# A change to a kernel

A Trainium2 kernel in raw Bass. Each change is traced through the code before it is run; then its result is given, and at the end why.

## The inputs

From the reference program:

~~~python
kernel_name = 'mk_macaron_d2_jaxref_r8_f7df9a'
~~~

The reference program's inputs, by name, type and shape:

~~~text
L0_attn_x: float32 [2, 1024, 256]
L0_attn_ln1_g: float32 [256]
L0_attn_ln1_b: float32 [256]
L0_attn_ln2_g: float32 [256]
L0_attn_ln2_b: float32 [256]
L0_attn_tm_decay: float32 [256]
L0_attn_tm_first: float32 [256]
L0_attn_tm_mk: float32 [1, 1, 256]
L0_attn_tm_mv: float32 [1, 1, 256]
L0_attn_tm_mr: float32 [1, 1, 256]
L0_attn_Wk: float32 [256, 256]
L0_attn_Wv: float32 [256, 256]
L0_attn_Wr: float32 [256, 256]
L0_attn_Wo: float32 [256, 256]
L0_attn_cm_mk: float32 [1, 1, 256]
L0_attn_cm_mr: float32 [1, 1, 256]
L0_attn_Wkey: float32 [1024, 256]
L0_attn_Wval: float32 [256, 1024]
L0_attn_Wcr: float32 [256, 256]
L0_ffn_gate_w: float32 [256, 8]
L0_ffn_w_gate: float32 [8, 256, 176]
L0_ffn_w_up: float32 [8, 256, 176]
L0_ffn_w_down: float32 [8, 176, 256]
L0_ffn_sw_gate: float32 [256, 352]
L0_ffn_sw_up: float32 [256, 352]
L0_ffn_sw_down: float32 [352, 256]
L1_attn_W_in: float32 [768, 256]
L1_attn_b_in: float32 [768]
L1_attn_W_out: float32 [256, 256]
L1_attn_b_out: float32 [256]
L1_ffn_gate_w: float32 [256, 32]
L1_ffn_wg: float32 [32, 256, 96]
L1_ffn_wu: float32 [32, 256, 96]
L1_ffn_wd: float32 [32, 96, 256]
L1_ffn_sg: float32 [256, 192]
L1_ffn_su: float32 [256, 192]
L1_ffn_sd: float32 [192, 256]
~~~

## The kernel

This version passes the check below. Parts that the changes do not touch are left out, as marked.

~~~python
import math
from contextlib import ExitStack
import concourse.bass as bass
from concourse import mybir
F32 = mybir.dt.float32
F32R = mybir.dt.float32r
I32 = mybir.dt.int32
ACT = mybir.ActivationFunctionType
ALU = mybir.AluOpType
AX = mybir.AxisListType
P = 128
D = 256
KD = D // P
BATCH, SEQ = 2, 1024
NTOK = BATCH * SEQ
BT = 512
NB = NTOK // BT
NT = BT // P
TT = NTOK // P
ST = SEQ // P
# ... lines 21 to 28 left out
        self.E, self.K, self.H, self.parts = experts, top, width, parts
# ... lines 30 to 35 left out
        self.NG = NT * top
        self.early = [min(self.PAIRS, (top * (t + 1) + experts) // 2) for t in range(TT)]
LY = [Layer(8, 2, 176, 2), Layer(32, 6, 96, 1)]
LAYER = [LY[0], LY[0], LY[1], LY[1]]
PAIR0 = [0, LY[0].PAIRS, 2 * LY[0].PAIRS, 2 * LY[0].PAIRS + LY[1].PAIRS]
GATHER0 = [0, NB * LY[0].NG, 2 * NB * LY[0].NG, 2 * NB * LY[0].NG + NB * LY[1].NG]
SH0, SH1 = 3, 2
CW0 = 3 * D
H1 = LY[1].H
EWS = 4 * H1 + D
HID = 8
SQW = KD * D
# ... lines 48 to 55 left out
        self.i, self.kind, self.f, self.b, self.c, self.bank, self.group = i, kind, f, b, c, bank, group
        self.first, self.last = c == 0, c == n - 1
        self.prods = prods
        self.H = H1 if kind == "s1" else P
def chunk_table():
    table, runs, group, prods = [], {}, [0], [0]
    def add(key, kind, f, b, n, banks):
        first = len(table)
# ... lines 64 to 82 left out
CH, RUN = chunk_table()
# ... lines 84 to 89 left out
def program(nc, x_in, w0s, w0e, wsq, wa0, w1, wsh1, win, wout, gate0, gate1, vecs, rope, bcol, brow, ident_in, tri_in, cvec_in, xd, yd, out):
    place = [32 * -(-nc.sbuf_base // 32)]
    def sb(name, shape, dt, at=None):
        size = 4
        for n in shape[1:]:
            size *= n
        if at is None:
            at = place[0]
            place[0] += 32 * -(-size // 32)
        return nc.alloc_sbuf_tensor_at(name, shape, dt, offset=at)
    def area(at):
        upto = [at]
        def inside(name, shape, dt):
            n = 4 * math.prod(shape[1:])
            at = upto[0]
            upto[0] += 32 * -(-n // 32)
            return sb(name, shape, dt, at)
        return inside, upto
    with ExitStack() as ctx:
# ... lines 109 to 112 left out
        ones = one[:, 0:1].broadcast_to([P, P])
# ... lines 114 to 116 left out
        graw = [sb("graw0", [P, KD, 8], F32), sb("graw1", [P, KD, 32], F32)]
# ... lines 118 to 124 left out
        mask = sb("mask", [P, NT, 32], F32R)
# ... lines 126 to 145 left out
        XT = sb("XT", [P, TT, D], F32)
        xnt = sb("xnt", [P, TT, D], F32)
# ... lines 148 to 150 left out
        WH = sb("WH", [P, HID * 2 * SQW], F32R)
# ... lines 152 to 155 left out
        tb_at = place[0]
# ... lines 157 to 166 left out
        inside, upto = area(r2_at + NB * 4 * KD * BT * 2)
# ... lines 168 to 170 left out
        inside, upto = area(s_at)
# ... lines 172 to 175 left out
        inside, upto = area(r2_at)
        XA = inside("XA", [P, 2, NT, D], F32)
# ... lines 178 to 185 left out
        XH, XP = {}, {}
        for b in range(NB):
            XH[0, b] = sb(f"XH0_{b}", [P, 2, KD, BT], F32R, r2_at + b * 8192)
            XP[b] = sb(f"XP{b}", [P, KD, BT], F32, r2_at + b * 8192 + 4096)
        inside, upto = area(r1_at)
        OPC = [inside(f"OPC{i}", [P, 2, KD, BT], F32R) for i in range(2)]
        XH[1, 0] = inside("XH1_0", [P, 2, KD, BT], F32R)
        XH[1, 1] = inside("XH1_1", [P, 2, KD, BT], F32R)
        assert upto[0] <= tb_at
        XH[1, 2] = sb("XH1_2", [P, 2, KD, BT], F32R, kw_at)
        XH[1, 3] = sb("XH1_3", [P, 2, KD, BT], F32R, r2_at)
# ... lines 197 to 205 stand in the diff
        COS = inside("COS", [P, SEQ], F32)
        SIN = inside("SIN", [P, SEQ], F32)
        WOUT = inside("WOUT", [P, KD, D], F32)
        WSH = inside("WSH", [P, KD, D], F32)
        BCOL = inside("BCOL", [P, 8], F32)
        BROW = inside("BROW", [P, D], F32)
        XF = inside("XF", [P, 2, KD, BT], F32)
        assert upto[0] <= tb_at
        qt_at = upto[0]
        QT = inside("QT", [P, 2, KD, BT], F32)
        KB = inside("KB", [P, 2, KD, BT], F32)
        SQ = inside("SQ", [P, KD, BT], F32)
        TA = inside("TA", [P, BT], F32)
        TB = inside("TB", [P, BT], F32)
        RN = inside("RN", [P, NT], F32)
        X32 = inside("X32", [P, KD, BT], F32)
        assert upto[0] <= tb_end, (upto[0], tb_end)
        inside, upto = area(r1_at)
# ... lines 224 to 234 stand in the diff
        def halves(ch):
            if ch.kind == "s0":
                at = lambda part, a, n: W0S[:, (2 * ch.c + part) * CW0 + a:(2 * ch.c + part) * CW0 + a + n]
                return ([[at(p, k * P, P) for p in range(2)] for k in range(KD)],
                        [[at(p, D + k * P, P) for p in range(2)] for k in range(KD)],
                        [at(p, 2 * D, D) for p in range(2)])
            if ch.kind == "s1":
                at = lambda part, a, n, h=P: WS1[0:h, (2 * ch.c + part) * EWS + a:(2 * ch.c + part) * EWS + a + n]
# ... lines 243 to 245 left out
            at = lambda part, a, n: WH[:, (2 * ch.c + part) * SQW + a:(2 * ch.c + part) * SQW + a + n]
# ... lines 247 to 252 left out
        def tiles_of(b):
            return slice(b * NT, (b + 1) * NT)
        consts_in, consts_ready, raw_in = sem("consts_in"), sem("consts_ready"), sem("raw_in")
        x_landed = [sem(f"x_landed{b}") for b in range(NB)]
        raw_landed = [sem(f"raw_landed{i}") for i in range(SH0)]
        wa_in, x_split = sem("wa_in"), sem("x_split")
        hi_split, w_ready = sem("hi_split"), sem("w_ready")
        w0e_in, wsq_in, w1_in, sh1_in, att_in = sem("w0e_in"), sem("wsq_in"), sem("w1_in"), sem("sh1_in"), sem("att_in")
# ... lines 261 to 263 left out
        g_used, out_sent, dv = sem("g_used"), sem("out_sent"), sem("dv")
        class NormSems:
            def __init__(self, name):
                self.var, self.inv, self.scale = sem(name + "_var"), sem(name + "_inv"), sem(name + "_scale")
                self.rows, self.turned = sem(name + "_rows"), sem(name + "_turned")
                self.hi, self.lo = sem(name + "_hi"), sem(name + "_lo")
        F_NORM = [NormSems(f"nf{f}") for f in range(4)]
        T1_NORM, T2_NORM, AT_NORM = NormSems("nt1"), NormSems("nt2"), NormSems("nat")
        class RouteSems:
            def __init__(self):
                self.logits = sem("rt_logits")
                self.zed = sem("rt_zed")
                self.score = sem("rt_score")
                self.mask = sem("rt_mask")
# ... lines 278 to 352 left out
        RT, CK, TL, A0, A1 = RouteSems(), ChunkSems(), TileSems(), Mix0Sems(), AttnSems()
        pieces = [(w0s[c], W0S, 2 * c * CW0, CW0) for c in range(SH0)] + [(wa0[h], WH, 2 * h * SQW, SQW) for h in range(HID)]
        SPLIT0, SPLIT1 = SH0, SH0 + HID
# ... lines 356 to 365 left out
        def _(sp):
# ... lines 367 to 378 left out
            rows, left = NTOK, LY[0].ROWS
# ... lines 380 to 387 left out
            def tiles(f, between=None):
                ly = LAYER[f]
                sp.wait_ge(scattered[f], 16 * NB * ly.NG)
                for i in range(ly.PAIRS):
                    q = PAIR0[f] + i
                    if i >= X_RING:
                        sp.wait_ge(TL.turned, q - X_RING + 1)
                    sp.dma_start(xd_in[:, q % X_RING], pairs_of(xd[f // 2])[i]).then_inc(TL.landed[q % X_RING], 16)
                    if between:
                        between(i)
# ... lines 398 to 433 left out
        def _(pool):
            def split(i, raw, dst, start, n):
                nc.gpsimd.tensor_scalar(dst[:, start:start + n], raw, 1.0, 0.0, ALU.mult, ALU.add).then_inc(hi_split, 1)
                pool.wait_ge(hi_split, i + 1)
                nc.gpsimd.tensor_tensor(dst[:, start + n:start + 2 * n], raw, dst[:, start:start + n].bitcast(F32),
                                        ALU.subtract).then_inc(w_ready, 1)
# ... lines 440 to 445 left out
            def inverse(norm, b):
                pool.wait_ge(norm.var, b + 1)
                power(rs[:, 1, tiles_of(b)], rs[:, 0, tiles_of(b)], NT).then_inc(norm.inv, 1)
# ... lines 449 to 452 left out
            def scatter(f, b):
                ly = LAYER[f]
                if b == 0 and f % 2 == 0:
                    pool.wait_ge(filled[f // 2], 16 * (-(-ly.ROWS // NTOK)))
                pool.wait_ge(RT.slots, NB * f + b + 1)
                pool.wait_ge(F_NORM[f].rows, NT * (b + 1))
                for t in range(b * NT, (b + 1) * NT):
                    for k in range(ly.K):
                        nc.gpsimd.indirect_dma_start(xd[f // 2][:, :], bass.IndirectOffsetOnAxis(ap=slot_of[:, t, k:k + 1], axis=0),
                                                     xnt[:, t, :], None).then_inc(scattered[f], 16)
            def gather(f, t):
                ly = LAYER[f]
                sent_upto(pool, PAIR0[f] + ly.early[t])
                for m in range(t * ly.K, (t + 1) * ly.K):
                    _, k, n = gather_of(f, m)
                    if n >= G_RING:
                        pool.wait_ge(g_used, n - G_RING + 1)
                    nc.gpsimd.indirect_dma_start(G[:, n % G_RING, :], None, yd[f // 2][0:ly.early[t] * 2 * P, :],
                                                 bass.IndirectOffsetOnAxis(ap=slot_of[:, t, k:k + 1], axis=0)).then_inc(g_landed[n % G_RING], 16)
# ... lines 472 to 485 left out
            pool.wait_ge(w_ready, SPLIT1)
# ... lines 487 to 489 left out
            def difference(b, which, done):
                nc.gpsimd.tensor_tensor(Dl[:, :, :], Hb[which][:, :, 1:BT + 1], Hb[which][:, :, 0:BT], ALU.subtract).then_inc(done, 1)
            for s in range(STAGES):
# ... lines 493 to 502 left out
                if 0 <= b2 < NB:
# ... lines 504 to 508 left out
                    difference(b2, 1, A0.dl2)
                    pool.wait_ge(T2_NORM.rows, NT * (b2 + 1))
                    pool.wait_ge(A0.xa, b2 + 1)
                    nc.gpsimd.tensor_tensor(XT[:, tiles_of(b2), :], XT[:, tiles_of(b2), :], XA[:, b2 % 2], ALU.add).then_inc(A0.xx, 1)
                if b1 + 1 < NB:
# ... lines 514 to 525 stand in the diff
                if t in (5, 9, 13):
                    inverse(AT_NORM, (t - 5) // 4)
            for b in range(NB):
                scatter(3, b)
            for t in range(TT):
                gather(3, t)
        @block.tensor
        def _(pe):
            mm = nc.tensor.matmul
            def turn(norm, b, src, bank):
                pe.wait_ge(norm.rows, NT * (b + 1))
                for k in range(KD):
                    for a in range(NT):
                        last = nc.tensor.transpose(ps[:, bank + k, a * P:(a + 1) * P], src[:, b * NT + a, k * P:(k + 1) * P], ident[:, :])
                last.then_inc(norm.turned, 1)
            def logits(f, b, bank):
                ly = LAYER[f]
                pe.wait_ge(F_NORM[f].lo, b + 1)
                for a in range(NT):
                    terms = [(x, g, k) for x, g in ((0, 0), (0, 1), (1, 0)) for k in range(KD)]
                    for i, (x, g, k) in enumerate(terms):
# ... lines 547 to 565 stand in the diff
            def gate_up(ch, ahead):
                if ch.kind == "c":
                    if ch.first:
                        pe.wait_ge(w_ready, SPLIT1)
                    pe.wait_ge(T2_NORM.lo, ch.b + 1)
                    x = OPC[ch.b % 2]
                else:
                    if ch.first:
                        pe.wait_ge(w_ready, SPLIT0 if ch.kind == "s0" else SPLIT2)
                    pe.wait_ge(F_NORM[ch.f].lo, ch.b + 1)
                    x = XH[ch.f, ch.b]
                for old in ahead:
                    if old.kind == "c":
                        pe.wait_ge(CK.silu, old.i + 1)
                    else:
                        pe.wait_ge(CK.prod, old.prods)
# ... lines 582 to 588 left out
                last.then_inc(CK.gu, 1)
            def down(ch):
                if ch.first:
                    pe.wait_ge(CK.sum, ch.group)
                    for h in range(2):
                        mm(ps[:, YB + h, :], one[64:P, 0:1].broadcast_to([64, P]), tri[64:P, 0:64].unsqueeze(1).broadcast_to([64, 8, 64]), start=True, stop=False)
                pe.wait_ge(CK.lo, ch.i + 1)
# ... lines 596 to 600 left out
                last.then_inc(CK.down, 1)
# ... lines 602 to 607 left out
            def shared(f, b):
                chunks = RUN["s", f, b][0]
                for i, ch in enumerate(chunks):
                    gate_up(ch, taken_over(ch))
                    if i >= 1:
                        down(chunks[i - 1])
                down(chunks[-1])
# ... lines 615 to 622 left out
            def tiles(f, beside=None):
# ... lines 624 to 628 left out
                def turned(q):
# ... lines 630 to 685 left out
            def first_prepare():
                chunks = [ch for b in range(NB) for ch in RUN["s", 0, b][0]]
                def turned(b):
                    if b:
                        pe.wait_ge(F_NORM[0].hi, b)
                    turn(F_NORM[0], b, xnt, B_BANK)
                def first_logits(b):
                    pe.wait_ge(F_NORM[0].hi, b + 1)
                    if b:
                        pe.wait_ge(RT.zed, b)
                    E = LY[0].E
# ... lines 697 to 700 left out
                    last.then_inc(RT.logits, 1)
                def ranked(b):
                    if b:
                        pe.wait_ge(RT.slots, b)
                    rank(0, b, A_BANK + 1)
                def chunk(k):
                    if k == SH0:
                        pe.wait_ge(RT.zed, NB)
                        pe.wait_ge(RT.slots, NB)
# ... lines 710 to 723 left out
                ranked(2)
                chunk(1)
                ranked(3)
                for k in range(2, len(chunks)):
                    chunk(k)
                    if k == 5:
# ... lines 730 to 752 stand in the diff
                    for k in range(KD):
                        last = mm(ps[:, A_BANK + m, :], square(i, k, m * P, P), src[:, k, :], start=(k == 0), stop=(k == KD - 1))
                last.then_inc(done, 1)
            def to_rows(b, i, src, done, ready, bank):
                pe.wait_ge(ready, b + 1)
                for a in range(NT):
                    for k in range(KD):
                        last = mm(ps[:, bank + a // 2, (a % 2) * D:(a % 2 + 1) * D], src[:, k, a * P:(a + 1) * P], square(i, k, 0, D),
# ... lines 761 to 861 left out
            def logits_of(b):
                pe.wait_ge(F_NORM[3].hi, b + 1)
                E = LY[1].E
# ... lines 865 to 883 left out
            def window():
                n = len(SETS)
                attend(0, 0, 2 * n)
                pe.wait_ge(AT_NORM.hi, 2)
                turn(AT_NORM, 2, xnt, B_BANK)
                project_out(0)
                pe.wait_ge(AT_NORM.hi, 3)
# ... lines 891 to 899 left out
                pe.wait_ge(F_NORM[3].lo, 2)
# ... lines 901 to 905 left out
                pe.wait_ge(AT_NORM.hi, 4)
# ... lines 907 to 913 left out
                pe.wait_ge(RT.slots, NB * 3 + NB)
                expert_row(3, A_BANK)
            pe.wait_ge(consts_in, 48)
            pe.wait_ge(consts_ready, 1)
            first_prepare()
            pe.wait_ge(CK.sum, GROUP["s", 0, 3] + 1)
            tiles(0)
            pe.wait_ge(TL.y, PAIR0[1])
            mixing()
# ... lines 923 to 931 stand in the diff
            pe.wait_ge(CK.sum, GROUP["s", 3, 3] + 1)
            tiles(3)
        @block.scalar
        def _(act):
            fn = nc.scalar.activation
            def std(norm, b):
                act.wait_ge(norm.var, b + 1)
                fn(rs[:, 3, tiles_of(b)], rs[:, 0, tiles_of(b)], ACT.Sqrt).then_inc(norm.inv, 1)
            def rows(norm, b, src):
                act.wait_ge(norm.scale, b + 1)
                for a in range(NT):
                    t = b * NT + a
                    fn(xnt[:, t, :], src[:, a, :], ACT.Identity, bias=rs[:, 2, t:t + 1], scale=rs[:, 1, t:t + 1]).then_inc(norm.rows, 1)
            def high(f, b, bank):
                act.wait_ge(F_NORM[f].turned, b + 1)
                fn(XH[f, b][:, 0], ps[:, bank:bank + 2, :], ACT.Copy).then_inc(F_NORM[f].hi, 1)
            def score(f, b, bank):
                E = LAYER[f].E
                if f < 2:
                    act.wait_ge(RT.zed, NB * f + b + 1)
                    fn(sc[:, tiles_of(b), 0:E], sc[:, tiles_of(b), 0:E], ACT.Exp).then_inc(RT.score, 1)
                else:
                    act.wait_ge(RT.logits, NB * f + b + 1)
                    fn(sc[:, tiles_of(b), 0:E], ps[:, bank, 0:NT * E].rearrange("p (t e) -> p t e", t=NT), ACT.Sigmoid).then_inc(RT.score, 1)
            def silu(ch):
                act.wait_ge(CK.gu, ch.i + 1)
                if ch.i >= 2:
                    act.wait_ge(CK.lo, ch.i - 1)
                fn(S_of[ch.kind][0:ch.H, ch.i % 2, :], ps[0:ch.H, ch.bank, :], ACT.Silu).then_inc(CK.silu, 1)
            def hidden(ch):
                if ch.kind == "c":
                    act.wait_ge(CK.silu, ch.i + 1)
                else:
                    act.wait_ge(CK.prod, ch.prods)
                if ch.i >= 2:
                    act.wait_ge(CK.down, ch.i - 1)
                fn(HL_of[ch.kind][0:ch.H, 0, ch.i % 2, :], S_of[ch.kind][0:ch.H, ch.i % 2, :], ACT.Copy).then_inc(CK.hi, 1)
            def shared(f, b):
                chunks = RUN["s", f, b][0]
                for i, ch in enumerate(chunks):
                    silu(ch)
                    if i:
                        hidden(chunks[i - 1])
                hidden(chunks[-1])
            def first_prepare():
# ... lines 977 to 979 left out
                def plain(b):
                    act.wait_ge(F_NORM[0].turned, b + 1)
                    fn(XP[b][:, :, :], ps[:, B_BANK:B_BANK + 2, :], ACT.Copy).then_inc(F_NORM[0].hi, 1)
                def split_high(b):
                    act.wait_ge(F_NORM[0].hi, b + 1)
                    fn(XH[0, b][:, 0], XP[b][:, :, :], ACT.Copy).then_inc(x_split, 1)
# ... lines 986 to 999 left out
                score(0, 2, A_BANK)
                plain(3)
                split_high(1)
                score(0, 3, A_BANK)
                for k in range(len(chunks)):
                    chunk(k)
                    if k == 1:
                        split_high(2)
# ... lines 1008 to 1031 stand in the diff
                hth = THT if f < 2 else 2
                n_h = 2 * ly.parts * P
                def turned(q):
                    act.wait_ge(TL.turned, q + 1)
                    if q >= 2:
                        act.wait_ge(TL.gu, q - 1)
                    fn(xT[:, q % 2].rearrange("p a k t -> p (a k t)"), ps[:, TX, :], ACT.Copy).then_inc(TL.xT, 1)
                def hturned(q):
# ... lines 1040 to 1042 left out
                    fn(hT[0:ly.part, q % 2].rearrange("p a t -> p (a t)")[:, 0:n_h], ps[0:ly.part, hth, 0:n_h], ACT.Copy).then_inc(TL.hT, 1)
                def gate(q):
                    act.wait_ge(TL.gu, q + 1)
# ... lines 1046 to 1051 left out
                    fn(hid[:, q % 2, :, 0:ly.H], src, ACT.Silu).then_inc(TL.silu, 1)
# ... lines 1053 to 1176 left out
            def plain(b):
                act.wait_ge(F_NORM[3].turned, b + 1)
                if b:
                    act.wait_ge(RT.logits, NB * 3 + b)
                fn(X32[:, :, :], ps[:, B_BANK:B_BANK + 2, :], ACT.Copy).then_inc(F_NORM[3].hi, 1)
            def split_high(b):
                fn(XH[3, b][:, 0], ps[:, B_BANK:B_BANK + 2, :], ACT.Copy).then_inc(RT.zed, 1)
            def route_rows(b):
                std(F_NORM[3], b)
                rows(F_NORM[3], b, XT[:, tiles_of(b), :])
            def window():
# ... lines 1188 to 1211 left out
                rows(F_NORM[3], 3, XT[:, tiles_of(3), :])
                score(3, 2, A_BANK + 1)
                plain(3)
                split_high(3)
                score(3, 3, A_BANK + 1)
                for b in range(NB):
                    shared(3, b)
            act.wait_ge(consts_ready, 1)
# ... lines 1220 to 1227 stand in the diff
        @block.vector
        def _(dve):
            tt, ts, stt, copy = nc.vector.tensor_tensor, nc.vector.tensor_scalar, nc.vector.scalar_tensor_tensor, nc.vector.tensor_copy
            class Steps:
                def __init__(self):
# ... lines 1233 to 1248 left out
            def stats(norm, b, src):
                moments(b, src)
                ts(rs[:, 0, tiles_of(b)], mv[:, tiles_of(b), 1], EPS, None, ALU.add).then_inc(norm.var, 1)
            def offsets(norm, b, root=False):
                dve.wait_ge(norm.inv, b + 1)
                if root:
                    st.do(nc.vector.reciprocal(rs[:, 1, tiles_of(b)], rs[:, 3, tiles_of(b)]))
                    st.sync()
                stt(rs[:, 2, tiles_of(b)], mv[:, tiles_of(b), 0], -1.0, rs[:, 1, tiles_of(b)], ALU.mult, ALU.mult).then_inc(norm.scale, 1)
            def lead_stats(b):
                if b:
                    dve.wait_ge(T1_NORM.rows, NT * b)
# ... lines 1261 to 1274 left out
            def low(f, b, bank):
                dve.wait_ge(F_NORM[f].hi, b + 1)
                tt(XH[f, b][:, 1], ps[:, bank:bank + 2, :], XH[f, b][:, 0].bitcast(F32), ALU.subtract).then_inc(F_NORM[f].lo, 1)
            def zed(f, b, bank):
                E = LAYER[f].E
                logit = ps[:, bank, 0:NT * E].rearrange("p (t e) -> p t e", t=NT)
                dve.wait_ge(RT.logits, NB * f + b + 1)
                st.do(nc.vector.tensor_reduce(smax[:, :], logit, AX.X, ALU.max))
                st.sync()
                tt(sc[:, tiles_of(b), 0:E], logit, smax[:, :].unsqueeze(2).broadcast_to([P, NT, E]), ALU.subtract).then_inc(RT.zed, 1)
            def chosen(f, b):
# ... lines 1286 to 1288 left out
                dve.wait_ge(RT.score, NB * f + b + 1)
# ... lines 1290 to 1308 left out
                if b or f:
                    dve.wait_ge(RT.ranked, NB * f + b)
                now, nxt, couple = prefix[b % 2], prefix[(b + 1) % 2], pick[:, 0:2, :]
                f32 = lambda v: v.bitcast(F32)
                if b == 0:
                    st.do(nc.vector.memset(f32(now[:, 0, 0:E]), 0.0))
                st.do(ts(mask[:, :, 0:E], rest[:, :, 0:E], -2.0, None, ALU.is_equal))
                st.sync()
                st.do(tt(now[:, 1, 0:E], f32(now[:, 0, 0:E]), f32(mask[:, 0, 0:E]), ALU.add))
                st.do(tt(couple[:, :, 0:E], f32(mask[:, 0:NT:2, 0:E]), f32(mask[:, 1:NT:2, 0:E]), ALU.add))
                st.sync()
                st.do(tt(now[:, 2, 0:E], f32(now[:, 0, 0:E]), couple[:, 0, 0:E], ALU.add))
                st.do(tt(couple[:, 1, 0:E], couple[:, 0, 0:E], couple[:, 1, 0:E], ALU.add))
# ... lines 1322 to 1328 stand in the diff
                flat = lambda v: v[:, :, :].rearrange("p t e -> p (t e)")[:, 0:n]
                by_tile = lambda v: v.rearrange("p (t e) -> p t e", t=NT)
                more, room, opened, upto = flat(eq[0]), flat(eq[1]), flat(pick), flat(rest)
                at = lambda v, t: v[:, t * E:(t + 1) * E]
# ... lines 1333 to 1339 stand in the diff
                    st.do(nc.vector.memset(pages[:, :], 0.0))
                dve.wait_ge(RT.ranked, NB * f + b + 1)
                st.do(ts(bs, total, 1.0 / P, ROUND, ALU.mult, ALU.add))
                st.sync()
                st.do(ts(now, bs, -ROUND, None, ALU.add))
                st.sync()
                st.do(tt(more, now, old, ALU.subtract))
                st.do(stt(room, old, float(P), rank, ALU.mult, ALU.is_gt))
# ... lines 1348 to 1376 left out
                ts(slot_of[:, tiles_of(b), :], v8[:, tiles_of(b), :], -1.0, BIG, ALU.mult, ALU.add).then_inc(RT.slots, 1)
# ... lines 1378 to 1397 left out
            def experts(f, bank):
                dve.wait_ge(RT.erow, f + 1)
                copy(emap[0:1, 0:LAYER[f].TILES], ps[0:1, bank, 0:LAYER[f].TILES]).then_inc(RT.emap, 1)
            def weights(f, b):
                ly = LAYER[f]
                E, K = ly.E, ly.K
                for k in range(0, K, 2):
                    for i in range(2):
                        st.do(tt(eq[i][:, :, 0:E], val[:, tiles_of(b), 0:E], v8[:, tiles_of(b), k + i:k + i + 1].broadcast_to([P, NT, E]), ALU.is_equal))
                    st.sync()
                    for i in range(2):
                        st.do(tt(eq[i][:, :, 0:E], eq[i][:, :, 0:E], sc[:, tiles_of(b), 0:E], ALU.mult))
                    st.sync()
                    for i in range(2):
                        st.do(nc.vector.tensor_reduce(wt[:, tiles_of(b), k + i], eq[i][:, :, 0:E], AX.X, ALU.add))
                    st.sync()
                stt(wt[:, tiles_of(b), 0:K], wt[:, tiles_of(b), 0:K], 0.5, tot[:, 1, tiles_of(b)].unsqueeze(2).broadcast_to([P, NT, K]),
                    ALU.mult, ALU.mult).then_inc(RT.wt, 1)
            def prod(ch):
                if ch.kind == "c":
                    return
                dve.wait_ge(CK.silu, ch.i + 1)
                rows = S_of[ch.kind][0:ch.H, ch.i % 2, :]
                tt(rows, rows, ps[0:ch.H, ch.bank + 1, :], ALU.mult).then_inc(CK.prod, 1)
            def low_hidden(ch):
                dve.wait_ge(CK.hi, ch.i + 1)
                hl = HL_of[ch.kind]
                tt(hl[0:ch.H, 1, ch.i % 2, :], S_of[ch.kind][0:ch.H, ch.i % 2, :], hl[0:ch.H, 0, ch.i % 2, :].bitcast(F32), ALU.subtract).then_inc(CK.lo, 1)
            def finish(ch):
                rows = XT[:, tiles_of(ch.b), :].rearrange("p a d -> p (a d)")
                sums = ps[:, YB:YB + 2, :].rearrange("p a n -> p (a n)")
                dve.wait_ge(CK.down, ch.i + 1)
                if ch.kind == "c":
# ... lines 1431 to 1435 left out
                    stt(rows, gate, 0.5, rows, ALU.mult, ALU.add).then_inc(CK.sum, 1)
                else:
                    stt(rows, sums, 0.5, rows, ALU.mult, ALU.add).then_inc(CK.sum, 1)
            def shared(f, b):
                chunks = RUN["s", f, b][0]
                for i, ch in enumerate(chunks):
                    prod(ch)
                    if i:
                        low_hidden(chunks[i - 1])
                low_hidden(chunks[-1])
                finish(chunks[-1])
            def gathered(f, m):
                t, k, n = gather_of(f, m)
                if m % LAYER[f].NG == 0:
                    dve.wait_ge(RT.wt, NB * f + t // NT + 1)
                    dve.wait_ge(CK.sum, GROUP["s", f, t // NT] + 1)
                dve.wait_ge(g_landed[n % G_RING], 16 * (n // G_RING + 1))
# ... lines 1453 to 1460 stand in the diff
                q0, q1 = PAIR0[f], PAIR0[f] + ly.PAIRS
                ty = TY if f < 2 else 3
                done = [0]
                def gated(q):
                    dve.wait_ge(TL.silu, q + 1)
                    if f < 2:
                        src = ps[:, TGU:TGU + 2, ly.H:2 * ly.H]
                    else:
                        src = ps[:, TGU, 0:4 * ly.H].rearrange("p (a u h) -> p a u h", a=2, u=2)[:, :, 1, :]
                    tt(hid[:, q % 2, :, 0:ly.H], hid[:, q % 2, :, 0:ly.H], src, ALU.mult).then_inc(TL.hid, 1)
                def rows(q):
                    dve.wait_ge(TL.down, q + 1)
                    if q >= Y_RING:
                        dve.wait_ge(TL.sent[q % Y_RING], 16 * (q // Y_RING))
                    copy(yo[:, q % Y_RING].rearrange("p a d -> p (a d)"), ps[:, ty, :]).then_inc(TL.y, 1)
                for q in range(q0, q1):
                    gated(q)
                    if q > q0:
                        rows(q - 1)
                    if f < 2 and q - q0 < NB:
                        weights(f, q - q0)
                    for _ in range(per_pair):
                        m = done[0]
                        if m < NB * ly.NG and q - q0 >= ly.early[m // ly.K] + after:
                            gathered(f, m)
                            done[0] += 1
                    if beside:
                        beside(q - q0)
                rows(q1 - 1)
                return done[0]
            def first_prepare():
                chunks = [ch for b in range(NB) for ch in RUN["s", 0, b][0]]
                def first_stats(b):
                    dve.wait_ge(x_landed[b], 16)
                    stats(F_NORM[0], b, XT[:, tiles_of(b), :])
                def split_low(b):
                    dve.wait_ge(x_split, b + 1)
                    dve.wait_ge(RT.logits, b + 1)
                    tt(XH[0, b][:, 1], XP[b][:, :, :], XH[0, b][:, 0].bitcast(F32), ALU.subtract).then_inc(F_NORM[0].lo, 1)
# ... lines 1500 to 1529 left out
                for k in range(2, len(chunks)):
                    chunk(k)
                    if k == 3:
                        split_low(2)
                    if k == 6:
                        split_low(3)
                        experts(0, B_BANK)
                low_hidden(chunks[-1])
# ... lines 1538 to 1566 stand in the diff
                return last
            def mixing():
                stream, summed = [], []
                def finished(lag):
                    while len(summed) > lag:
# ... lines 1572 to 1574 left out
                dve.wait_ge(w_ready, SPLIT1)
                lead_stats(0)
                lead_offsets(0)
                for s in range(STAGES):
# ... lines 1579 to 1581 left out
                    for j in range(max(8, len(chunks))):
# ... lines 1583 to 1601 left out
                        if j == 2 and nn:
                            dve.wait_ge(CK.sum, GROUP["c", n] + 1)
# ... lines 1604 to 1637 left out
                        if j == 7 and t1:
                            rows = XA[:, b1 % 2].rearrange("p a d -> p (a d)")
# ... lines 1640 to 1686 left out
            def added(s, h):
                rows = XT[:, s * ST + 2 * h:s * ST + 2 * h + 2, :].rearrange("p t d -> p (t d)")
# ... lines 1689 to 1696 left out
            def first_turns(i):
                NG = LY[1].NG
# ... lines 1699 to 1709 left out
            def window(first):
                f = 3
                NG = LY[1].NG
# ... lines 1713 to 1784 left out
            for l in range(2):
                st.do(copy(gsplit[l][:, 0], graw[l][:, :, :]))
            st.sync()
            for l in range(2):
                st.do(tt(gsplit[l][:, 1], graw[l][:, :, :], gsplit[l][:, 0].bitcast(F32), ALU.subtract))
            copy(tri[:, :], val[:, 2:6, :].rearrange("p a e -> p (a e)")).then_inc(consts_ready, 1)
            dve.wait_ge(consts_in, 48)
            first_prepare()
            m = tiles(0, 2, 3)
# ... lines 1794 to 1803 stand in the diff
            gathered_all(3, m)
def by_k(w):
    return w.reshape(KD, P, -1).transpose(1, 0, 2).reshape(P, -1)
def padded(w, axis, n):
    import numpy as np
# ... lines 1809 to 1811 left out
def expert_table(gate, up, down, ly):
    import numpy as np
    E, H = ly.E, ly.H
    gu = np.concatenate([gate, up], axis=2).reshape(E, KD, P, 2 * H).transpose(0, 2, 1, 3).reshape(E, P, KD * 2 * H)
    d = padded(down.reshape(E, ly.parts, ly.part, D).transpose(0, 2, 1, 3).reshape(E, ly.part, ly.parts * D), 1, P)
    return np.concatenate([gu, d], axis=2)
def kernel(**inputs):
# ... lines 1819 to 1833 left out
    half = lambda w, c: by_k(w[:, c * H1:(c + 1) * H1])
# ... lines 1835 to 1839 left out
    first, second = np.arange(P), P + np.arange(P)
# ... lines 1841 to 1847 left out
    half = D // 2
# ... lines 1849 to 1868 left out
~~~

## The check

Each version is built for the chip and then run in the instruction-level simulator with its race detector on. The run must end, and the outputs must be finite and agree with the reference within bounds. A version can fail by a data race, a semaphore race, a deadlock, NaN or inf, wrong values, a read of memory that it has not written, or a refusal by the build. The simulator fills memory that was never written with NaN and refuses most reads of bytes that still belong to an earlier tile. The race detector takes semaphore waits and drains, with what follows from them, as order. Queue order serves between TensorE's matmuls and transposes, except in the row-tile case below; on another engine it does not order a compute instruction's write after an earlier compute instruction's read, whatever the distance. It also counts as data races, when nothing orders them, two engines on one PSUM bank and 32-partition quadrant, reads included; two matmuls from different row tiles of one tiling mode into one bank and quadrant; and two Pool instructions in which different Q7 cores both read or both write the same 16 partitions, the cores being counted from each operand's start partition. A wait on an engine's compute instruction covers its earlier compute instructions. Most reads of SBUF or PSUM bytes last written under another tensor's name are refused, padding included.

## Change 1, to the kernel above

~~~diff
--- before.py
+++ after.py
@@ -197,9 +197,9 @@
         inside, upto = area(w_at)
         WE = inside("WE", [P, LY[1].E * LY[1].EW], F32)
         WS1 = inside("WS1", [P, SH1 * 2 * EWS], F32R)
+        ring_at = upto[0]
         ring = [inside(f"XHr{i}", [P, 2, KD, BT], F32R) for i in range(2)]
-        for b in range(NB):
-            XH[2, b] = ring[b % 2]
+        X2 = [sb(f"X2_{b}", [P, KD, BT], F32, ring_at + b * KD * BT * 4) for b in range(NB)]
         assert upto[0] <= r1_at
         inside, upto = area(r1_at)
         WIN = inside("WIN", [P, KD, 4 * D], F32)
@@ -224,11 +224,16 @@
         S1 = inside("S1", [P, 2, BT], F32)
         HL1 = inside("HL1", [P, 2, 2, BT], F32R)
         stage1 = inside("stage1", [P, SH1, EWS], F32)
+        early_ring = [inside(f"XHe{i}", [P, 2, KD, BT], F32R) for i in range(2)]
+        for b in range(NB):
+            XH[2, b] = early_ring[b % 2]
+        assert upto[0] <= tb_at
         XH[3, 0], XH[3, 1] = ring
         XH[3, 2] = sb("XH3_2", [P, 2, KD, BT], F32R, qt_at - 2 * KD * BT * 4)
         XH[3, 3] = sb("XH3_3", [P, 2, KD, BT], F32R, qt_at)
         ps = ctx.enter_context(nc.psum_tensor("ps", [P, 8, BT], F32))
         YB, A_BANK, B_BANK = 0, 4, 6
+        ROUTE, TURN2 = 4, 5
         TX, TGU, THT, TY = 0, 1, 3, 7
         S_of = {"s0": S0, "c": S0, "s1": S1}
         HL_of = {"s0": HL0, "c": HL0, "s1": HL1}
@@ -514,12 +519,14 @@
                     inverse_lead(b1 + 1)
                 if 0 <= r < NB:
                     scatter(1, r)
-            for t in range(TT):
+            for t in range(3 * NT):
                 gather(1, t)
-            for c in range(SH1):
-                pool.wait_ge(sh1_in, 16 * SH1)
-                split(SPLIT1 + c, stage1[:, c, :], WS1, 2 * c * EWS, EWS)
-            for b in range(NB):
+                if t in (4, 8):
+                    inverse(F_NORM[2], t // 4 - 1)
+            scatter(2, 0)
+            for t in range(3 * NT, TT):
+                gather(1, t)
+            for b in range(1, NB):
                 scatter(2, b)
             for t in range(TT):
                 gather(2, t)
@@ -547,19 +554,20 @@
                         last = mm(ps[:, bank, a * ly.E:(a + 1) * ly.E], XH[f, b][:, x, k, a * P:(a + 1) * P], gsplit[f // 2][:, g, k, :],
                                   start=(i == 0), stop=(i == len(terms) - 1))
                 last.then_inc(RT.logits, 1)
-            def rank(f, b, bank):
+            def rank(f, b, bank, at=0):
                 E = LAYER[f].E
                 pe.wait_ge(RT.mask, NB * f + b + 1)
                 now, nxt = prefix[b % 2], prefix[(b + 1) % 2]
-                ranks = ps[:, bank, 0:NT * E].rearrange("p (t e) -> p t e", t=NT)
+                n = NT * E
+                ranks = ps[:, bank, at:at + n].rearrange("p (t e) -> p t e", t=NT)
                 mm(ranks, tri[:, :], mask[:, :, 0:E], start=True, stop=False)
                 mm(ranks, ones, now[:, :, 0:E], start=False, stop=True)
                 half = lambda n: half_page[:, :].broadcast_to([P, n])
-                upto = ps[:, bank, NT * E:(2 * NT - 1) * E].rearrange("p (t e) -> p t e", t=NT - 1)
-                mm(upto, ones, now[:, 1:NT, 0:E], start=True, stop=False)
-                mm(ps[:, bank, NT * E:(2 * NT - 1) * E], ones, half((NT - 1) * E), start=False, stop=True)
-                mm(ps[:, bank, (2 * NT - 1) * E:2 * NT * E], ones, nxt[:, 0, 0:E], start=True, stop=False)
-                mm(ps[:, bank, (2 * NT - 1) * E:2 * NT * E], ones, half(E), start=False, stop=True).then_inc(RT.ranked, 1)
+                upto, total = ps[:, bank, at + n:at + 2 * n - E], ps[:, bank, at + 2 * n - E:at + 2 * n]
+                mm(upto.rearrange("p (t e) -> p t e", t=NT - 1), ones, now[:, 1:NT, 0:E], start=True, stop=False)
+                mm(upto, ones, half(n - E), start=False, stop=True)
+                mm(total, ones, nxt[:, 0, 0:E], start=True, stop=False)
+                mm(total, ones, half(E), start=False, stop=True).then_inc(RT.ranked, 1)
             def expert_row(f, bank):
                 pe.wait_ge(RT.ecol, f + 1)
                 mm(ps[0:1, bank, 0:P], ecol[:, 13:14], ident[:, :], start=True, stop=True).then_inc(RT.erow, 1)
@@ -730,23 +738,47 @@
                         expert_row(0, B_BANK)
                 for ch in chunks[-2:]:
                     down(ch)
-            def prepare(f):
-                for p in range(NB + 1):
-                    if p < NB:
-                        if p:
-                            pe.wait_ge(F_NORM[f].lo, p)
-                        turn(F_NORM[f], p, xnt, B_BANK)
-                    if p:
-                        if p >= 2:
-                            pe.wait_ge(RT.slots, NB * f + p - 1)
-                        rank(f, p - 1, A_BANK + 1)
-                    if p < NB:
-                        if p:
-                            pe.wait_ge(RT.mask, NB * f + p)
-                        logits(f, p, A_BANK)
-                    if p:
-                        shared(f, p - 1)
-                expert_row(f, A_BANK)
+            def route_turn(b):
+                if b:
+                    pe.wait_ge(F_NORM[2].hi, b)
+                turn(F_NORM[2], b, xnt, TURN2)
+            def route_logits(b):
+                pe.wait_ge(F_NORM[2].hi, b + 1)
+                E = LY[1].E
+                if b:
+                    pe.wait_ge(RT.score, NB * 2 + b)
+                for a in range(NT):
+                    for k in range(KD):
+                        last = mm(ps[:, ROUTE, a * E:(a + 1) * E], X2[b][:, k, a * P:(a + 1) * P], graw[1][:, k, :], start=(k == 0), stop=(k == KD - 1))
+                last.then_inc(RT.logits, 1)
+            def route_rank(b):
+                if b:
+                    pe.wait_ge(RT.slots, NB * 2 + b)
+                rank(2, b, ROUTE, NT * LY[1].E)
+            def route_beside(i):
+                if i == 14:
+                    route_turn(0)
+                if i == 15:
+                    route_logits(0)
+                if i == 17:
+                    route_rank(0)
+                    route_turn(1)
+                if i == 18:
+                    route_logits(1)
+            def prepare2():
+                route_rank(1)
+                route_turn(2)
+                shared(2, 0)
+                route_logits(2)
+                route_rank(2)
+                shared(2, 1)
+                route_turn(3)
+                route_logits(3)
+                shared(2, 2)
+                route_rank(3)
+                shared(2, 3)
+                pe.wait_ge(RT.slots, NB * 2 + NB)
+                expert_row(2, A_BANK)
             def project(b, i, src, done, ready):
                 pe.wait_ge(ready, b + 1)
                 for m in range(KD):
@@ -923,9 +955,9 @@
             pe.wait_ge(RT.slots, NB + NB)
             expert_row(1, A_BANK)
             pe.wait_ge(CK.sum, GROUP["s", 1, 3] + 1)
-            tiles(1)
+            tiles(1, route_beside)
             pe.wait_ge(TL.y, PAIR0[2])
-            prepare(2)
+            prepare2()
             pe.wait_ge(CK.sum, GROUP["s", 2, 3] + 1)
             tiles(2, first_turns)
             window()
@@ -1008,24 +1040,49 @@
                     if k == 4:
                         split_high(3)
                 hidden(chunks[-1])
-            def prepare(f):
-                if f:
-                    std(F_NORM[f], 0)
-                rows(F_NORM[f], 0, XT[:, tiles_of(0), :])
-                for p in range(NB + 1):
-                    if p < NB:
-                        if f >= 2 and p >= 2:
-                            act.wait_ge(CK.gu, RUN["s", f, p - 2][0][-1].i + 1)
-                            act.wait_ge(RT.logits, NB * f + p - 1)
-                        high(f, p, B_BANK)
-                    if p + 1 < NB:
-                        if f:
-                            std(F_NORM[f], p + 1)
-                        rows(F_NORM[f], p + 1, XT[:, tiles_of(p + 1), :])
-                    if p < NB:
-                        score(f, p, A_BANK)
-                    if p:
-                        shared(f, p - 1)
+            def route_rows(b):
+                rows(F_NORM[2], b, XT[:, tiles_of(b), :])
+            def route_plain(b):
+                act.wait_ge(F_NORM[2].turned, b + 1)
+                fn(X2[b][:, :, :], ps[:, TURN2:TURN2 + 2, :], ACT.Copy).then_inc(F_NORM[2].hi, 1)
+            def route_split(b):
+                act.wait_ge(F_NORM[2].hi, b + 1)
+                if b >= 2:
+                    act.wait_ge(CK.gu, RUN["s", 2, b - 2][0][-1].i + 1)
+                fn(XH[2, b][:, 0], X2[b][:, :, :], ACT.Copy).then_inc(x_split, 1)
+            def route_beside(i):
+                if i == 12:
+                    route_rows(0)
+                if i == 14:
+                    route_plain(0)
+                if i == 15:
+                    score(2, 0, ROUTE)
+                if i == 16:
+                    route_rows(1)
+                if i == 17:
+                    route_plain(1)
+                if i == 18:
+                    score(2, 1, ROUTE)
+            def prepare2():
+                std(F_NORM[2], 2)
+                route_rows(2)
+                act.wait_ge(sh1_in, 16 * SH1)
+                for c in range(SH1):
+                    fn(WS1[:, 2 * c * EWS:(2 * c + 1) * EWS], stage1[:, c, :], ACT.Copy).then_inc(hi_split, 1)
+                route_split(0)
+                route_plain(2)
+                shared(2, 0)
+                score(2, 2, ROUTE)
+                route_split(1)
+                shared(2, 1)
+                std(F_NORM[2], 3)
+                route_rows(3)
+                route_plain(3)
+                score(2, 3, ROUTE)
+                route_split(2)
+                shared(2, 2)
+                route_split(3)
+                shared(2, 3)
             def tiles(f, beside=None):
                 ly = LAYER[f]
                 q0, q1 = PAIR0[f], PAIR0[f] + ly.PAIRS
@@ -1220,8 +1277,8 @@
             first_prepare()
             tiles(0)
             mixing()
-            tiles(1)
-            prepare(2)
+            tiles(1, route_beside)
+            prepare2()
             tiles(2, first_turns)
             window()
             tiles(3)
@@ -1322,7 +1379,7 @@
                 st.sync()
                 tt(now[:, 3, 0:E], f32(now[:, 2, 0:E]), f32(mask[:, 2, 0:E]), ALU.add)
                 tt(nxt[:, 0, 0:E], f32(now[:, 0, 0:E]), couple[:, 1, 0:E], ALU.add).then_inc(RT.mask, 1)
-            def slots(f, b, bank):
+            def slots(f, b, bank, start=0):
                 ly = LAYER[f]
                 E = ly.E
                 n = NT * E
@@ -1333,7 +1390,7 @@
                 bs = base[:, 0:n]
                 old, now = need[:, 0:n], need[:, E:n + E]
                 vals = val[:, tiles_of(b), 0:E]
-                rank, total = ps[:, bank, 0:n], ps[:, bank, n:2 * n]
+                rank, total = ps[:, bank, start:start + n], ps[:, bank, start + n:start + 2 * n]
                 if b == 0:
                     st.do(nc.vector.memset(need[:, 0:E], 0.0))
                     st.do(nc.vector.memset(last_of[:, 0:E], 0.0))
@@ -1453,8 +1510,8 @@
                 if k > 0:
                     dve.wait_ge(g_used, n)
                 stt(XT[:, t, :], G[:, n % G_RING, :], wt[:, t, k:k + 1], XT[:, t, :], ALU.mult, ALU.add).then_inc(g_used, 1)
-            def gathered_all(f, first=0):
-                for m in range(first, NB * LAYER[f].NG):
+            def gathered_all(f, first=0, end=None):
+                for m in range(first, NB * LAYER[f].NG if end is None else end):
                     gathered(f, m)
             def tiles(f, per_pair, after, beside=None):
                 ly = LAYER[f]
@@ -1538,29 +1595,55 @@
                 for ch in chunks[-2:]:
                     if ch.last:
                         finish(ch)
-            def prepare(f):
-                stats(F_NORM[f], 0, XT[:, tiles_of(0), :])
-                offsets(F_NORM[f], 0, f > 0)
-                for p in range(NB + 1):
-                    if p < NB:
-                        if p + 1 < NB:
-                            if f == 0:
-                                dve.wait_ge(x_landed[p + 1], 16)
-                            stats(F_NORM[f], p + 1, XT[:, tiles_of(p + 1), :])
-                        low(f, p, B_BANK)
-                    if p:
-                        slots(f, p - 1, A_BANK + 1)
-                    if p + 1 < NB:
-                        offsets(F_NORM[f], p + 1, f > 0)
-                    if p < NB and f < 2:
-                        zed(f, p, A_BANK)
-                    if p:
-                        shared(f, p - 1)
-                    if p < NB:
-                        chosen(f, p)
-                experts(f, A_BANK)
+            def route_stats(b):
+                dve.wait_ge(g_used, GATHER0[1] + (b + 1) * LY[0].NG)
+                stats(F_NORM[2], b, XT[:, tiles_of(b), :])
+            def route_slots(b):
+                slots(2, b, ROUTE, NT * LY[1].E)
+            def route_low(b):
+                dve.wait_ge(x_split, NB + b + 1)
+                tt(XH[2, b][:, 1], X2[b][:, :, :], XH[2, b][:, 0].bitcast(F32), ALU.subtract).then_inc(F_NORM[2].lo, 1)
+            def route_beside(i):
+                if i == 11:
+                    route_stats(0)
+                if i == 12:
+                    offsets(F_NORM[2], 0)
+                if i == 15:
+                    route_stats(1)
+                if i == 16:
+                    offsets(F_NORM[2], 1)
+                    chosen(2, 0)
+                if i == 17:
+                    route_slots(0)
+                if i == 19:
+                    chosen(2, 1)
+            def prepare2(first):
+                route_slots(1)
+                gathered_all(1, first, 3 * LY[0].NG)
+                route_stats(2)
+                offsets(F_NORM[2], 2, True)
+                for c in range(SH1):
+                    at = 2 * c * EWS
+                    dve.wait_ge(hi_split, SPLIT1 + c + 1)
+                    tt(WS1[:, at + EWS:at + 2 * EWS], stage1[:, c, :], WS1[:, at:at + EWS].bitcast(F32), ALU.subtract).then_inc(w_ready, 1)
+                route_low(0)
+                shared(2, 0)
+                chosen(2, 2)
+                route_slots(2)
+                route_low(1)
+                shared(2, 1)
+                gathered_all(1, 3 * LY[0].NG)
+                route_stats(3)
+                offsets(F_NORM[2], 3, True)
+                route_low(2)
+                chosen(2, 3)
+                shared(2, 2)
+                route_slots(3)
+                route_low(3)
+                shared(2, 3)
                 for b in range(NB):
-                    weights(f, b)
+                    weights(2, b)
+                experts(2, A_BANK)
             def mix(dst, which, name):
                 for k in range(KD):
                     last = stt(dst[:, k, :], Dl[:, k, :], col(name, k), Hb[which][:, k, 0:BT], ALU.mult, ALU.add)
@@ -1794,10 +1877,8 @@
             gathered_all(0, m)
             dve.wait_ge(g_used, GATHER0[1])
             mixing()
-            m = tiles(1, 2, 3)
-            gathered_all(1, m)
-            dve.wait_ge(g_used, GATHER0[2])
-            prepare(2)
+            m = tiles(1, 2, 3, route_beside)
+            prepare2(m)
             m = tiles(2, 2, 4, first_turns)
             window(m)
             m = tiles(3, 2, 4)
~~~

### Trace

1. The diff, in order.
 - X2[b], four 4096-byte fp32 buffers, overlays ring at ring_at. XH[2,b] moves to early_ring behind stage1.
 - ROUTE is bank 4; TURN2 is banks 5 and 6.
 - Pool: inverse(F_NORM[2]) for b=0,1 and scatter(2,0) move into gather(1); the WS1 split leaves Pool.
 - PE: rank takes a column offset. route_turn, route_logits and route_rank run at pairs 14, 15, 17 and 18 of tiles(1); the rest is prepare2.
 - ACT: route_rows, route_plain, route_split, and the high half of WS1.
 - DVE: slots offset, gathered_all end, route_stats, route_low, the low half of WS1, chosen and slots beside the tiles.

2. Space. In the r1 area, S1 is 4096 bytes, HL1 8192, stage1 2*640*4 = 5120 and early_ring 16384, in all 33792. The earlier r1 area holds OPC and XH1_0/1, 32768, under the same bound. Whether 1024 further bytes fit depends on left-out lines 148 to 155. X2 takes 16384, exactly the ring. What else lives at ring_at during tiles(1) is also left out.

3. Tile banks. For f<2, TX=0, TGU=1 and 2, THT=3, TY=7. Banks 4, 5 and 6 are free of tile work. NT*E = 128, so logits take columns 0:128, ranks 128:256 and totals 256:384 of bank 4. That fits 512, and start clears bits, not data.

4. Do the stats come after the gathers? early[t] = t+5, and with after=3 and two per pair, t is added at q = t+8. At q=11 t=3 is done, 8 gathers; route_stats(0) wants GATHER0[1]+8. At q=15 t=7 is done, 16. At q=19 t=11 is done, so m=24, and gathered_all(1, 24, 24) is empty before route_stats(2). All counts match.

5. Pool deadlock? After gather(1,4) Pool waits for var 1, given at DVE q=11, which needs only t up to 3. After gather(1,8) it waits for var 2, given at q=15, needing t up to 7. offsets(1) at q=16 comes after gathered t=8, already issued. scatter(2,0) follows gather(1,11) and waits for RT.slots 9, from DVE q=17, which needs t up to 9. Pairs 18 and 19 need t=10 and 11, both issued. No cycle.

6. F_NORM[2].inv has Pool increments for b=0,1 and ACT's for b=2,3. DVE waits for inv 2 in offsets(1) before it gives var 3, for which ACT std(2) waits. The two writers are ordered. x_split goes from 4 to 8, and route_low waits for NB+b+1, consistent.

7. WS1: ACT raises hi_split to SPLIT1+1 and +2 after Pool's earlier splits, whose w_ready SPLIT1 was waited for before mixing. DVE waits for SPLIT1+c+1 and raises w_ready. Only ACT can supply those values. ACT reaches these writes after std(2), which needs var 3, which follows rows(q1-1) of tiles(1), so PE has finished its tile reads. stage1 is covered by sh1_in. Closed.

8. prepare2 crosswise. PE shared(2,0) needs lo 1: DVE route_low(0) needs x_split 5, from ACT route_split(0), ahead of ACT shared. PE logits(2) follows shared(2,0), ACT score(2,2) follows its shared, and DVE chosen(2,2) follows its shared. PE turn(3) follows shared(2,1), and ACT rows(3) and plain(3) follow its shared(2,1). DVE low(2) waits for split(2) behind score(2,3), which PE logits(3) feeds without DVE's later work. It ends.

9. Overwrites. XH[2,2] replaces XH[2,0]: ACT waits for the last gate/up of run 0, and DVE's low half waits for x_split. slot_of for tiles 0 to 3 is rewritten at q=17, after g_landed for those gathers. sc tile 0 is rewritten after weights(1,0) through the var, inv, scale and turn chain. wt is written only after every layer 1 gather. All are covered.

10. Bank 4 between engines, b=0. ACT score(2,0) waits for RT.logits 9. DVE chosen(2,0) waits for RT.score 9 and raises RT.mask 9. route_rank(0) waits for it, so PE writes after ACT's read. DVE route_slots(0) waits for RT.ranked 9 and reads `ps[:, bank, start:start + n]` and the totals.

11. Is route_logits(1) ordered behind those reads? PE issues it at pair 18 with `pe.wait_ge(F_NORM[2].hi, 2)` and `pe.wait_ge(RT.score, 9)`. Score 9 precedes the mask. hi 2 comes from route_plain(1), fed by stats(1) at DVE 15, offsets(1) at DVE 16 and rows(1) at ACT 16. All of it is before route_slots(0) at DVE 17. Neither wait covers the slots reads. On PE, RT.slots 9 is waited for only in route_rank, after logits(1).

12. Could the tile waits cover it? DVE pair 17 is gated(17), rows(16), gathers, then slots(0). gate/up of pair 18 reuses banks 1 and 2 and needs gated(17) done; down(17) reuses bank 7 and needs rows(16). Both come before slots(0). Only a wait for gated(18) or rows(17) ahead of beside(18) would cover it. PE lines 624 to 685 are left out, so that is not shown. DVE runs rows(q-1) after gated(q), so down lags a pair.

13. The Trainium skill's PSUM page says two engines on one bank and quadrant collide whatever the columns, so separate column ranges in bank 4 do not help.

14. Later trips. logits(2) needs hi 3, whose chain starts at route_stats(2), after slots(1). logits(3) likewise follows slots(2). rank(1..3) wait for RT.slots. expert_row(2) waits for 12. Only b=1 lacks its own edge.

15. Weighing: counts, deadlock and layer 2 hand-overs close. The open place is PE route_logits(1) writing bank 4 against DVE slots(0) reading it. No printed wait orders them, and the tile waits implied by single buffering stop one step short. The forecast is a PSUM bank race, with doubt from the hidden PE tile loop and the 1024 bytes of step 2.

Verdict before the run: it fails with a data race (chance of passing: 45 in 100).

### Result

The version deadlocked.

~~~text
DeadlockException: Deadlock detected!
simulate(): machine quiescent with 11 timeline(s) still parked — deadlock:
  Core 0: ACT waits for DVE, DVE waits for ACT.
  Core 0: ACT is stuck at I-16617 (Activation, kernel.py:971): nf3_var (Sem155) is 0 and must be >= 1. DVE I-21367 (TensorScalarPtr, kernel.py:1308) would add 1, but comes 860 instructions after I-20013, where DVE is stuck; 3 more instructions would add to it.
  Core 0: DVE is stuck at I-20013 (TensorTensor, kernel.py:1527): tl_silu (Sem203) is 33 and must be >= 34. ACT I-16633 (Activation, kernel.py:1109) would add 1, but comes 12 instructions after I-16617, where ACT is stuck; 134 more instructions would add to it.
  Core 0: PL is stuck at I-1152 (EventSemaphore, just before kernel.py:475): tl_sent1 (Sem214) is 160 and must be >= 176. ACT I-16627 (DMACopy, kernel.py:1112) would add 16, but comes 7 instructions after I-16617, where ACT is stuck; 45 more instructions would add to it.
  Core 0: PE is stuck at I-7018 (EventSemaphore, just befo
~~~

## Trying a fix

In the message, ACT is stuck in `std` on nf3_var, `F_NORM[3].var`, while DVE's missing tl_silu 34 belongs to pair 33, inside `tiles(1)`. ACT's new `route_beside` calls `route_rows(0)` at i == 12. The change defined `route_rows` for `F_NORM[2]`, but the same ACT body later defines `route_rows` again with `std(F_NORM[3], b)`. A nested call looks the name up when it runs, so it gets the later body. DVE gives that var 860 instructions on, and needs silu from ACT first. Pool's tl_sent1 wait for 176 also hangs on ACT; PE's line is cut. The repair must give all four calls the `F_NORM[2]` rows. Writing `rows` out there leaves the later definition alone. Separately, step 11 leaves `route_logits(1)` unordered behind the slots reads; waiting for `RT.slots` there mends it.

~~~diff
--- before.py
+++ after.py
@@ -747,5 +747,5 @@
                 E = LY[1].E
                 if b:
-                    pe.wait_ge(RT.score, NB * 2 + b)
+                    pe.wait_ge(RT.slots, NB * 2 + b)
                 for a in range(NT):
                     for k in range(KD):
@@ -1041,6 +1041,4 @@
                         split_high(3)
                 hidden(chunks[-1])
-            def route_rows(b):
-                rows(F_NORM[2], b, XT[:, tiles_of(b), :])
             def route_plain(b):
                 act.wait_ge(F_NORM[2].turned, b + 1)
@@ -1053,5 +1051,5 @@
             def route_beside(i):
                 if i == 12:
-                    route_rows(0)
+                    rows(F_NORM[2], 0, XT[:, tiles_of(0), :])
                 if i == 14:
                     route_plain(0)
@@ -1059,5 +1057,5 @@
                     score(2, 0, ROUTE)
                 if i == 16:
-                    route_rows(1)
+                    rows(F_NORM[2], 1, XT[:, tiles_of(1), :])
                 if i == 17:
                     route_plain(1)
@@ -1066,5 +1064,5 @@
             def prepare2():
                 std(F_NORM[2], 2)
-                route_rows(2)
+                rows(F_NORM[2], 2, XT[:, tiles_of(2), :])
                 act.wait_ge(sh1_in, 16 * SH1)
                 for c in range(SH1):
@@ -1077,5 +1075,5 @@
                 shared(2, 1)
                 std(F_NORM[2], 3)
-                route_rows(3)
+                rows(F_NORM[2], 3, XT[:, tiles_of(3), :])
                 route_plain(3)
                 score(2, 3, ROUTE)
~~~

ACT at pair 12 now waits for `F_NORM[2].scale`, which DVE gives at its own pair 12, so the cycle opens. The `RT.slots` wait for 9 at PE pair 18 needs DVE pair 17, whose rank comes at PE pair 17; 10 and 11 are also given without later PE work. It implies the score wait it replaces. The build has settled the 1024 bytes. Hidden owners of `ring_at`, further reused names and the left-out tile loop keep doubt. Chance of passing: 66 in 100.

The patched version passed the check.

The run confirms that the stall is gone and the order holds in the simulator; the patched version was not run on a chip. Writing the `F_NORM[2]` rows out cures the fault and keeps the change; a fresh helper name would also serve. The `RT.slots` wait was never tested alone, so step 11's race is neither proven nor excluded. The wait gives up any overlap of `route_logits(b)` with the previous block's slots work.

## Why change 1 failed

Python name binding decides the case, and it is visible in the code: of two definitions of one name in a function body, a call made after both gets the later. Before the change, `prepare` called `rows` with `F_NORM[f]` itself and took no helper name.

A chip would hang too. The order is in the emitted program, and the Trainium skill's page on debugging hangs lists unsatisfiable semaphore waits as a cause.

The trace in hindsight. No step checked whether the new helper names were already taken in the same block. Step 5 took ACT's part in the chain to RT.slots 9 as given and closed with "No cycle". Step 8, which ends with "It ends", and step 11, with "rows(1) at ACT 16", read ACT's `route_rows` as the F_NORM[2] version. The chains of steps 9 and 14 rest on the same reading, and step 15 repeated that deadlock closes. The verdict therefore named a data race where the run deadlocked. The printed `def route_rows(b):`, followed by `std(F_NORM[3], b)`, stands later in the ACT block and shows the rebinding before any run.

Step 11's bank race is a separate matter. The stop came before `route_logits(1)`, so the failing run did not test it. In the failing text, no printed wait orders logits(1) behind the reads of slots(0). The patched version waits for `RT.slots` there, so its pass does not tell whether the left-out tile loop already gave that order.

The recounts of steps 2 and 4 hold: 33792 against 32768 bytes, and early[t] = t+5.

To carry over. When a change adds nested helper functions to a long block that calls them through a closure, search that block, before and after, for any other binding of the same name. The binding in force when the call runs is the one used, and it may wait on another layer's semaphores.
